# A change to a kernel

A Trainium2 kernel in raw Bass. Each change is traced through the code before it is run; then its result is given, and at the end why.

## The inputs

From the reference program:

~~~python
kernel_name = 'mk_dlrm_tower_d1_rec_r8_616f02'
~~~

The reference program's inputs, by name, type and shape:

~~~text
dense_ctx: float32 [2048, 16]
ids: int32 [2048, 40]
tbl_0: float32 [1250, 64]
tbl_1: float32 [1000, 64]
tbl_2: float32 [1250, 64]
tbl_3: float32 [125000, 64]
tbl_4: float32 [1250, 64]
tbl_5: float32 [12500, 64]
tbl_6: float32 [1000, 64]
tbl_7: float32 [1000, 64]
tbl_8: float32 [1250, 64]
tbl_9: float32 [125000, 64]
tbl_10: float32 [1250, 64]
tbl_11: float32 [125000, 64]
tbl_12: float32 [12500, 64]
tbl_13: float32 [12500, 64]
tbl_14: float32 [12500, 64]
tbl_15: float32 [1250, 64]
tbl_16: float32 [1000, 64]
tbl_17: float32 [12500, 64]
tbl_18: float32 [12500, 64]
tbl_19: float32 [1000, 64]
tbl_20: float32 [12500, 64]
tbl_21: float32 [1250, 64]
tbl_22: float32 [1000, 64]
tbl_23: float32 [1250, 64]
tbl_24: float32 [1000, 64]
tbl_25: float32 [1000, 64]
tbl_26: float32 [1000, 64]
tbl_27: float32 [1250, 64]
tbl_28: float32 [1250, 64]
tbl_29: float32 [1000, 64]
tbl_30: float32 [1000, 64]
tbl_31: float32 [1000, 64]
tbl_32: float32 [1000, 64]
tbl_33: float32 [1250, 64]
tbl_34: float32 [1250, 64]
tbl_35: float32 [1250, 64]
tbl_36: float32 [1250, 64]
tbl_37: float32 [1250, 64]
tbl_38: float32 [1000, 64]
tbl_39: float32 [1250, 64]
W_top1: float32 [796, 512]
b_top1: float32 [512]
W_top2: float32 [512, 256]
b_top2: float32 [256]
W_top3: float32 [256, 1]
L0_rec_param: float32 [64, 780, 64]
~~~

## The kernel

This version passes the check below.

~~~python
from contextlib import ExitStack
import numpy as np
import concourse.bass as bass
from concourse import mybir
F32 = mybir.dt.float32
F32R = mybir.dt.float32r
I32 = mybir.dt.int32
ALU = mybir.AluOpType
ACT = mybir.ActivationFunctionType
P = 128
FIELDS = 40
E = 64
BATCH = 2048
HALVES = 2
HALF = BATCH // HALVES
BT = HALF // P
CH = 512
NCH = HALF // CH
DENSE = 16
H1, H2 = 512, 256
TILES = [(c, k) for c in range(FIELDS) for k in range((c + 1) // 2)]
NT = len(TILES)
GROUP = 4
NG = NT // GROUP
SLOTS = 16
KT = -(-NT // (GROUP * SLOTS))
W_TILES = 4
NW = NT // W_TILES
NAT_SLOTS = 4
U_SLOTS = 2
PROD_SLOTS = 8
W_SLOTS = 2
Q_SLOTS = 2
DENSE_ROW = 104
LAST = KT - 1
DMA = 16
def pair_index(r, c):
    return r * (2 * FIELDS - 1 - r) // 2 + c - r - 1
def z_rows():
    rows = np.full((KT, P), -1)
    for i, (c, k) in enumerate(TILES):
        block, j = divmod(i, GROUP * SLOTS)
        slot, group = divmod(j, GROUP)
        for half in range(2):
            if 2 * k + half < c:
                rows[block, 32 * group + 2 * slot + half] = pair_index(2 * k + half, c)
    return rows
def build(nc, tables, ids, w_pairs, w1, b1, w2, b2, w3, dense_t, identity, selectors, out):
    assert NT % GROUP == 0 and NT % W_TILES == 0 and NT % PROD_SLOTS == 0
    assert FIELDS % NAT_SLOTS == 0 and NW % W_SLOTS == 0 and PROD_SLOTS == 2 * GROUP
    with ExitStack() as ctx:
        def sb(name, shape, dt=F32):
            return ctx.enter_context(nc.sbuf_tensor(name, shape, dt))
        def ps(name, shape):
            return ctx.enter_context(nc.psum_tensor(name, shape, F32))
        def sem(name):
            return ctx.enter_context(nc.semaphore(name))
        ids_sb = sb("ids_sb", [P, FIELDS * BT], I32)
        nat = sb("nat", [P, NAT_SLOTS, BT, 2, E])
        emb_t = sb("emb_t", [P, FIELDS // 2, HALF])
        q_hi = sb("q_hi", [P, Q_SLOTS, HALF], F32R)
        q_lo = sb("q_lo", [P, Q_SLOTS, HALF], F32R)
        w_raw = sb("w_raw", [P, W_SLOTS, W_TILES * P])
        w_parts = sb("w_parts", [P, W_SLOTS, W_TILES * P], F32R)
        prod = sb("prod", [P, PROD_SLOTS, HALF])
        z_t = sb("z_t", [P, KT, HALF])
        w1_sb = sb("w1_sb", [P, KT, H1])
        w2_sb = sb("w2_sb", [P, H1 // P, H2])
        w3_sb = sb("w3_sb", [P, H2 // P])
        b1_sb = sb("b1_sb", [P, H1 // P])
        b2_sb = sb("b2_sb", [P, H2 // P])
        ident = sb("ident", [P, P])
        sel = sb("sel", [P, SLOTS, 32])
        y_sb = sb("y_sb", [1, CH])
        h1 = [prod[:, 2 * n:2 * n + 2, :].rearrange("p a (m x) -> p (a m) x", x=CH) for n in range(NCH)]
        h2 = [prod[:, 2 * NCH + n, :].rearrange("p (m x) -> p m x", x=CH) for n in range(NCH)]
        u = ps("u", [P, U_SLOTS, NCH, CH])
        e_dup = ps("e_dup", [P, HALF])
        z_ps = ps("z_ps", [P, NCH, CH])
        u_banks = u[:, :, :, :].rearrange("p s n x -> p (s n) x")
        consts_loaded = sem("consts_loaded")
        ids_loaded = sem("ids_loaded")
        mlp_weights_loaded = sem("mlp_weights_loaded")
        dense_loaded = sem("dense_loaded")
        gathered = [sem(f"gathered_{s}") for s in range(NAT_SLOTS)]
        w_raw_loaded = [sem(f"w_raw_loaded_{s}") for s in range(W_SLOTS)]
        slot_taken = sem("slot_taken")
        transposed = sem("transposed")
        doubled = sem("doubled")
        emb_ready = sem("emb_ready")
        q_lo_ready = sem("q_lo_ready")
        w_hi_ready = sem("w_hi_ready")
        w_parts_ready = sem("w_parts_ready")
        u_ready = sem("u_ready")
        prod_ready = sem("prod_ready")
        summed = sem("summed")
        z_copied = sem("z_copied")
        pad_set = sem("pad_set")
        h1_ready = sem("h1_ready")
        h1_relu = sem("h1_relu")
        h2_ready = sem("h2_ready")
        h2_relu = sem("h2_relu")
        y_ready = sem("y_ready")
        y_copied = sem("y_copied")
        y_stored = sem("y_stored")
        block = ctx.enter_context(nc.Block())
        def first_tile(c):
            return sum((cc + 1) // 2 for cc in range(c))
        @block.sync
        def _(sp):
            sp.dma_start(ident[:], identity).then_inc(consts_loaded, DMA)
            sp.dma_start(sel[:], selectors).then_inc(consts_loaded, DMA)
            with sp.Fori(0, HALVES) as half:
                lap = half + 1
                sp.wait_ge(doubled, lap * FIELDS)
                sp.dma_start(ids_sb[:], ids[bass.ds(half, 1)].rearrange("a p n -> (a p) n")
                             ).then_inc(ids_loaded, DMA)
                for j in range(NW):
                    sp.wait_ge(w_parts_ready, lap * NW + max(j - W_SLOTS + 1, 0))
                    for part in range(2):
                        sp.dma_start(w_raw[part * E:part * E + E, j % W_SLOTS, :], w_pairs[j]
                                     ).then_inc(w_raw_loaded[j % W_SLOTS], DMA)
                    if j == 4:
                        sp.wait_ge(pad_set, 1)
                        sp.wait_ge(h1_ready, lap * (NCH * H1 // P))
                        sp.dma_start(z_t[DENSE_ROW:DENSE_ROW + DENSE, LAST, :],
                                     dense_t[:, bass.ds(half * HALF, HALF)]).then_inc(dense_loaded, DMA)
        @block.gpsimd
        def _(pool):
            with pool.Fori(0, HALVES) as half:
                lap = half + 1
                pool.wait_ge(ids_loaded, half * DMA + DMA)
                for c in range(FIELDS):
                    pool.wait_ge(transposed, lap * FIELDS + max(c - NAT_SLOTS + 1, 0))
                    pool.sem_inc(slot_taken, 1)
                    for t in range(BT):
                        col = c * BT + t
                        nc.gpsimd.indirect_dma_start(
                            out=nat[:, c % NAT_SLOTS, t, 0, :], out_offset=None, in_=tables[c],
                            in_offset=bass.IndirectOffsetOnAxis(ap=ids_sb[:, col:col + 1], axis=0),
                        ).then_inc(gathered[c % NAT_SLOTS], DMA)
        @block.scalar
        def _(act):
            act.sem_inc(doubled, FIELDS)
            act.sem_inc(emb_ready, FIELDS)
            act.sem_inc(w_hi_ready, NW)
            act.sem_inc(z_copied, KT)
            act.sem_inc(h1_relu, NCH * H1 // P)
            act.sem_inc(h2_relu, NCH * H2 // P)
            act.sem_inc(y_copied, NCH)
            act.dma_start(w1_sb[:], w1).then_inc(mlp_weights_loaded, DMA)
            act.dma_start(w2_sb[:], w2).then_inc(mlp_weights_loaded, DMA)
            act.dma_start(w3_sb[:], w3).then_inc(mlp_weights_loaded, DMA)
            act.dma_start(b1_sb[:], b1).then_inc(mlp_weights_loaded, DMA)
            act.dma_start(b2_sb[:], b2).then_inc(mlp_weights_loaded, DMA)
            act.wait_ge(pad_set, 1)
            act.wait_ge(mlp_weights_loaded, 5 * DMA)
            def double_field(half, lap, c):
                slot = c % NAT_SLOTS
                act.wait_ge(gathered[slot], (half * (FIELDS // NAT_SLOTS) + c // NAT_SLOTS + 1) * (BT * DMA))
                nc.scalar.activation(nat[:, slot, :, 1, :], nat[:, slot, :, 0, :], ACT.Copy).then_inc(doubled, 1)
            def copy_field(half, lap, c):
                act.wait_ge(transposed, lap * FIELDS + c + 1)
                if c >= 1:
                    act.wait_ge(u_ready, lap * NT + (first_tile(c - 1) if c > Q_SLOTS else 0))
                    nc.scalar.activation(q_hi[:, c % Q_SLOTS, :], e_dup[:], ACT.Copy)
                if c == 0:
                    act.wait_ge(prod_ready, lap * NT)
                rows = slice((c % 2) * E, (c % 2) * E + E)
                nc.scalar.activation(emb_t[rows, c // 2, :], e_dup[rows, :], ACT.Copy).then_inc(emb_ready, 1)
            def split_w(half, lap, j):
                act.wait_ge(w_raw_loaded[j % W_SLOTS], (half * (NW // W_SLOTS) + j // W_SLOTS + 1) * 2 * DMA)
                act.wait_ge(u_ready, lap * NT + max(j - W_SLOTS + 1, 0) * W_TILES)
                nc.scalar.activation(w_parts[:, j % W_SLOTS, :], w_raw[:, j % W_SLOTS, :], ACT.Copy
                                     ).then_inc(w_hi_ready, 1)
            def copy_z(half, lap, block_of_z):
                act.wait_ge(summed, lap * NG + min((block_of_z + 1) * SLOTS, NG))
                if block_of_z == 0:
                    act.wait_ge(h1_ready, lap * (NCH * H1 // P))
                rows = slice(0, DENSE_ROW if block_of_z == LAST else P)
                nc.scalar.activation(z_t[rows, block_of_z, :], z_ps[rows, :, :], ACT.Copy
                                     ).then_inc(z_copied, 1)
            with act.Fori(0, HALVES) as half:
                lap = half + 1
                split_w(half, lap, 0)
                for c in range(2):
                    double_field(half, lap, c)
                    copy_field(half, lap, c)
                double_field(half, lap, 2)
                for i, (c, k) in enumerate(TILES):
                    if i % W_TILES == 0 and i // W_TILES + 1 < NW:
                        split_w(half, lap, i // W_TILES + 1)
                    if k == 0 and 1 < c + 1 < FIELDS:
                        copy_field(half, lap, c + 1)
                        if c >= 1 and c + 2 < FIELDS:
                            double_field(half, lap, c + 2)
                    g, at = divmod(i, GROUP)
                    if at == 1 and g >= 1 and g % SLOTS == 0:
                        copy_z(half, lap, g // SLOTS - 1)
                copy_z(half, lap, LAST)
                for n in range(NCH):
                    for m in range(H1 // P):
                        act.wait_ge(h1_ready, lap * (NCH * H1 // P) + n * (H1 // P) + m + 1)
                        nc.scalar.activation(h1[n][:, m, :], u_banks[:, m, :], ACT.Relu, bias=b1_sb[:, m:m + 1]
                                             ).then_inc(h1_relu, 1)
                    for m in range(H2 // P):
                        act.wait_ge(h2_ready, lap * (NCH * H2 // P) + n * (H2 // P) + m + 1)
                        nc.scalar.activation(h2[n][:, m, :], e_dup[:, m * CH:m * CH + CH], ACT.Relu,
                                             bias=b2_sb[:, m:m + 1]).then_inc(h2_relu, 1)
                    act.wait_ge(y_ready, lap * NCH + n + 1)
                    nc.scalar.activation(y_sb[:, :], z_ps[0:1, n, :], ACT.Copy).then_inc(y_copied, 1)
                    act.wait_ge(y_copied, lap * NCH + n + 1)
                    act.dma_start(out[:, bass.ds(half * HALF + n * CH, CH)], y_sb[:, :]).then_inc(y_stored, DMA)
                    act.wait_ge(y_stored, (half * NCH + n + 1) * DMA)
        @block.vector
        def _(dve):
            dve.sem_inc(q_lo_ready, FIELDS - 1)
            dve.sem_inc(w_parts_ready, NW)
            dve.sem_inc(prod_ready, NT)
            nc.vector.memset(z_t[96:P, LAST, :], 0.0).then_inc(pad_set, 1)
            def lo_of_field(half, lap, c):
                dve.wait_ge(emb_ready, lap * FIELDS + c + 1)
                nc.vector.tensor_tensor(q_lo[:, c % Q_SLOTS, :], e_dup[:],
                                        q_hi[:, c % Q_SLOTS, :].bitcast(F32), ALU.subtract
                                        ).then_inc(q_lo_ready, 1)
            def lo_of_w(half, lap, j):
                dve.wait_ge(w_hi_ready, lap * NW + j + 1)
                lo = w_parts[E:P, j % W_SLOTS, :]
                nc.vector.tensor_tensor(lo, w_raw[E:P, j % W_SLOTS, :], lo.bitcast(F32), ALU.subtract
                                        ).then_inc(w_parts_ready, 1)
            with dve.Fori(0, HALVES) as half:
                lap = half + 1
                lo_of_w(half, lap, 0)
                lo_of_field(half, lap, 1)
                for i, (c, k) in enumerate(TILES):
                    if k == 0:
                        dve.wait_ge(emb_ready, lap * FIELDS + c + 1)
                    if i % GROUP == 0:
                        dve.wait_ge(summed, lap * NG + max(i // GROUP - 1, 0))
                    dve.wait_ge(u_ready, lap * NT + i + 1)
                    nc.vector.tensor_tensor(prod[:, i % PROD_SLOTS, :],
                                            u[:, i % U_SLOTS, :, :].rearrange("p n x -> p (n x)"),
                                            emb_t[:, k, :], ALU.mult).then_inc(prod_ready, 1)
                    if i % W_TILES == 0 and i // W_TILES + 1 < NW:
                        lo_of_w(half, lap, i // W_TILES + 1)
                    if k == min(1, (c + 1) // 2 - 1) and c + 1 < FIELDS:
                        lo_of_field(half, lap, c + 1)
        @block.tensor
        def _(pe):
            pe.sem_inc(transposed, FIELDS)
            pe.sem_inc(u_ready, NT)
            pe.sem_inc(summed, NG)
            pe.sem_inc(h1_ready, NCH * H1 // P)
            pe.sem_inc(h2_ready, NCH * H2 // P)
            pe.sem_inc(y_ready, NCH)
            pe.wait_ge(consts_loaded, 2 * DMA)
            def transpose_field(half, lap, c):
                slot = c % NAT_SLOTS
                pe.wait_ge(doubled, lap * FIELDS + c + 1)
                pe.wait_ge(emb_ready, lap * FIELDS + c)
                if c == 0:
                    pe.wait_ge(h2_relu, lap * (NCH * H2 // P))
                if c >= 2:
                    pe.wait_ge(q_lo_ready, lap * (FIELDS - 1) + c - 1)
                for t in range(BT):
                    mm = nc.tensor.transpose(e_dup[:, t * P:t * P + P],
                                             nat[:, slot, t, :, :].rearrange("p a e -> p (a e)"), ident[:])
                mm.then_inc(transposed, 1)
            def contract(half, lap, i):
                c, k = TILES[i]
                j, at = divmod(i, W_TILES)
                if at == 0:
                    pe.wait_ge(w_parts_ready, lap * NW + j + 1)
                if k == 0:
                    pe.wait_ge(q_lo_ready, lap * (FIELDS - 1) + c)
                pe.wait_ge(prod_ready, lap * NT + max(i - U_SLOTS + 1, 0))
                w = w_parts[:, j % W_SLOTS, at * P:at * P + P]
                for n in range(NCH):
                    cols = slice(n * CH, n * CH + CH)
                    nc.tensor.matmul(u[:, i % U_SLOTS, n, :], w, q_hi[:, c % Q_SLOTS, cols],
                                     start=True, stop=False)
                    mm = nc.tensor.matmul(u[:, i % U_SLOTS, n, :], w, q_lo[:, c % Q_SLOTS, cols],
                                          start=False, stop=True)
                mm.then_inc(u_ready, 1)
            def sum_group(half, lap, g):
                block_of_z, slot = divmod(g, SLOTS)
                pe.wait_ge(prod_ready, lap * NT + GROUP * (g + 1))
                if slot == 0:
                    pe.wait_ge(z_copied, lap * KT + block_of_z)
                    if block_of_z == 0:
                        pe.wait_ge(y_copied, lap * NCH)
                last = slot == SLOTS - 1 or g == NG - 1
                for n in range(NCH):
                    for a in range(GROUP):
                        mm = nc.tensor.matmul(z_ps[32 * a:32 * a + 32, n, :], sel[:, slot, :],
                                              prod[:, (GROUP * g + a) % PROD_SLOTS, n * CH:n * CH + CH],
                                              start=(slot == 0), stop=last)
                mm.then_inc(summed, 1)
            def mlp(half, lap):
                pe.wait_ge(mlp_weights_loaded, 5 * DMA)
                pe.wait_ge(z_copied, lap * KT + KT)
                pe.wait_ge(dense_loaded, half * DMA + DMA)
                pe.wait_ge(prod_ready, lap * NT + NT)
                pe.wait_ge(emb_ready, lap * FIELDS + FIELDS)
                for n in range(NCH):
                    cols = slice(n * CH, n * CH + CH)
                    for m in range(H1 // P):
                        if n >= 1:
                            pe.wait_ge(h1_relu, lap * (NCH * H1 // P) + (n - 1) * (H1 // P) + m + 1)
                        for j in range(KT):
                            mm = nc.tensor.matmul(u_banks[:, m, :], w1_sb[:, j, m * P:m * P + P],
                                                  z_t[:, j, cols], start=(j == 0), stop=(j == KT - 1))
                        mm.then_inc(h1_ready, 1)
                    for m in range(H2 // P):
                        if n >= 1:
                            pe.wait_ge(h2_relu, lap * (NCH * H2 // P) + (n - 1) * (H2 // P) + m + 1)
                        for j in range(H1 // P):
                            if m == 0:
                                pe.wait_ge(h1_relu, lap * (NCH * H1 // P) + n * (H1 // P) + j + 1)
                            mm = nc.tensor.matmul(e_dup[:, m * CH:m * CH + CH], w2_sb[:, j, m * P:m * P + P],
                                                  h1[n][:, j, :], start=(j == 0), stop=(j == H1 // P - 1))
                        mm.then_inc(h2_ready, 1)
                    for j in range(H2 // P):
                        pe.wait_ge(h2_relu, lap * (NCH * H2 // P) + n * (H2 // P) + j + 1)
                        mm = nc.tensor.matmul(z_ps[0:1, n, :], w3_sb[:, j:j + 1], h2[n][:, j, :],
                                              start=(j == 0), stop=(j == H2 // P - 1))
                    mm.then_inc(y_ready, 1)
            with pe.Fori(0, HALVES) as half:
                lap = half + 1
                transpose_field(half, lap, 0)
                transpose_field(half, lap, 1)
                for i, (c, k) in enumerate(TILES):
                    contract(half, lap, i)
                    if k == 0 and c + 1 < FIELDS:
                        transpose_field(half, lap, c + 1)
                    g, at = divmod(i, GROUP)
                    if at == 1 and g >= 1:
                        sum_group(half, lap, g - 1)
                sum_group(half, lap, NG - 1)
                mlp(half, lap)
def kernel(**inputs):
    import concourse.bacc as bacc
    from concourse.bass_utils import run_bass_kernel_spmd
    a = {k: np.ascontiguousarray(v) for k, v in inputs.items()}
    param = np.concatenate([a["L0_rec_param"], np.zeros((E, 1, E), np.float32)], axis=1)
    order = [pair_index(2 * k + h, c) if 2 * k + h < c else -1 for c, k in TILES for h in range(2)]
    w_pairs = param[:, order, :].reshape(E, NW, W_TILES * P).transpose(1, 0, 2)
    rows = z_rows()
    w1_ext = np.concatenate([a["W_top1"], np.zeros((1, H1), np.float32)], axis=0)
    rows[LAST, DENSE_ROW:DENSE_ROW + DENSE] = FIELDS * (FIELDS - 1) // 2 + np.arange(DENSE)
    w1 = w1_ext[rows].transpose(1, 0, 2)
    selectors = np.zeros((P, SLOTS, 32), np.float32)
    for p in range(P):
        for s in range(SLOTS):
            selectors[p, s, 2 * s + p // E] = 1.0
    arrays = {f"tbl_{c}": a[f"tbl_{c}"] for c in range(FIELDS)}
    arrays |= {
        "ids": a["ids"].reshape(HALVES, BT, P, FIELDS).transpose(0, 2, 3, 1).reshape(HALVES, P, FIELDS * BT),
        "w_pairs": w_pairs,
        "w1": w1,
        "b1": a["b_top1"].reshape(H1 // P, P).T,
        "w2": a["W_top2"].reshape(H1 // P, P, H2).transpose(1, 0, 2),
        "b2": a["b_top2"].reshape(H2 // P, P).T,
        "w3": a["W_top3"].reshape(H2 // P, P).T,
        "dense_t": a["dense_ctx"].T,
        "identity": np.eye(P, dtype=np.float32),
        "selectors": selectors,
    }
    nc = bacc.Bacc("TRN2", target_bir_lowering=False, num_devices=1)
    feeds, aps = {}, {}
    for name, array in arrays.items():
        array = np.ascontiguousarray(array)
        feeds[f"in_{name}"] = array
        aps[name] = nc.dram_tensor(f"in_{name}", array.shape, mybir.dt.from_np(array.dtype),
                                   kind="ExternalInput").ap()
    out = nc.dram_tensor("y", (1, BATCH), F32, kind="ExternalOutput").ap()
    tables = [aps.pop(f"tbl_{c}") for c in range(FIELDS)]
    build(nc, tables, out=out, **aps)
    r = run_bass_kernel_spmd(nc, [feeds], core_ids=[0])
    return r.results[0]["y"].reshape(BATCH, 1)
~~~

## The check

Each version is built for the chip and then run in the instruction-level simulator with its race detector on. The run must end, and the outputs must be finite and agree with the reference within bounds. A version can fail by a data race, a semaphore race, a deadlock, NaN or inf, wrong values, a read of memory that it has not written, or a refusal by the build. The simulator fills memory that was never written with NaN and refuses most reads of bytes that still belong to an earlier tile. The race detector takes semaphore waits and drains, with what follows from them, as order. Queue order serves between TensorE's matmuls and transposes, except in the row-tile case below; on another engine it does not order a compute instruction's write after an earlier compute instruction's read, whatever the distance. It also counts as data races, when nothing orders them, two engines on one PSUM bank and 32-partition quadrant, reads included; two matmuls from different row tiles of one tiling mode into one bank and quadrant; and two Pool instructions in which different Q7 cores both read or both write the same 16 partitions, the cores being counted from each operand's start partition. A wait on an engine's compute instruction covers its earlier compute instructions. Most reads of SBUF or PSUM bytes last written under another tensor's name are refused, padding included.

## Change 1, to the kernel above

~~~diff
--- before.py
+++ after.py
@@ -19,6 +19,7 @@
 DENSE = 16
 H1, H2 = 512, 256
 TILES = [(c, k) for c in range(FIELDS) for k in range((c + 1) // 2)]
+PAIRS = FIELDS // 2
 NT = len(TILES)
 GROUP = 4
 NG = NT // GROUP
@@ -26,11 +27,15 @@
 KT = -(-NT // (GROUP * SLOTS))
 W_TILES = 4
 NW = NT // W_TILES
-NAT_SLOTS = 4
+NAT_SLOTS = 2
 U_SLOTS = 2
 PROD_SLOTS = 8
-W_SLOTS = 2
+PAIR_LAG = 4
+RAW_SLOTS = 2
+W_SLOTS = 4
+WC = W_TILES * P // 2
 Q_SLOTS = 2
+Q_DMAS = 2
 DENSE_ROW = 104
 LAST = KT - 1
 DMA = 16
@@ -45,9 +50,9 @@
             if 2 * k + half < c:
                 rows[block, 32 * group + 2 * slot + half] = pair_index(2 * k + half, c)
     return rows
-def build(nc, tables, ids, w_pairs, w1, b1, w2, b2, w3, dense_t, identity, selectors, out):
+def build(nc, tables, ids, w_pairs, w1, b1, w2, b2, w3, dense_t, identity, shifted_ones, out):
     assert NT % GROUP == 0 and NT % W_TILES == 0 and NT % PROD_SLOTS == 0
-    assert FIELDS % NAT_SLOTS == 0 and NW % W_SLOTS == 0 and PROD_SLOTS == 2 * GROUP
+    assert PAIRS % NAT_SLOTS == 0 and NW % W_SLOTS == 0 and NW % RAW_SLOTS == 0 and PROD_SLOTS == 2 * GROUP
     with ExitStack() as ctx:
         def sb(name, shape, dt=F32):
             return ctx.enter_context(nc.sbuf_tensor(name, shape, dt))
@@ -58,9 +63,12 @@
         ids_sb = sb("ids_sb", [P, FIELDS * BT], I32)
         nat = sb("nat", [P, NAT_SLOTS, BT, 2, E])
         emb_t = sb("emb_t", [P, FIELDS // 2, HALF])
-        q_hi = sb("q_hi", [P, Q_SLOTS, HALF], F32R)
-        q_lo = sb("q_lo", [P, Q_SLOTS, HALF], F32R)
-        w_raw = sb("w_raw", [P, W_SLOTS, W_TILES * P])
+        pair_parts = sb("pair_parts", [P, 2, HALF], F32R)
+        pair_hi, pair_lo = pair_parts[:, 0, :], pair_parts[:, 1, :]
+        q_parts = sb("q_parts", [P, Q_SLOTS, 2, HALF], F32R)
+        w_raw = sb("w_raw", [P, RAW_SLOTS, WC])
+        w_hi = sb("w_hi", [P, RAW_SLOTS, WC], F32R)
+        w_lo = sb("w_lo", [P, RAW_SLOTS, WC], F32R)
         w_parts = sb("w_parts", [P, W_SLOTS, W_TILES * P], F32R)
         prod = sb("prod", [P, PROD_SLOTS, HALF])
         z_t = sb("z_t", [P, KT, HALF])
@@ -70,12 +78,12 @@
         b1_sb = sb("b1_sb", [P, H1 // P])
         b2_sb = sb("b2_sb", [P, H2 // P])
         ident = sb("ident", [P, P])
-        sel = sb("sel", [P, SLOTS, 32])
-        y_sb = sb("y_sb", [1, CH])
+        ones = sb("ones", [P, 62])
         h1 = [prod[:, 2 * n:2 * n + 2, :].rearrange("p a (m x) -> p (a m) x", x=CH) for n in range(NCH)]
+        y_row = prod[0:1, PROD_SLOTS - 1, 0:CH]
         h2 = [prod[:, 2 * NCH + n, :].rearrange("p (m x) -> p m x", x=CH) for n in range(NCH)]
         u = ps("u", [P, U_SLOTS, NCH, CH])
-        e_dup = ps("e_dup", [P, HALF])
+        e_ps = ps("e_ps", [P, HALF])
         z_ps = ps("z_ps", [P, NCH, CH])
         u_banks = u[:, :, :, :].rearrange("p s n x -> p (s n) x")
         consts_loaded = sem("consts_loaded")
@@ -83,14 +91,16 @@
         mlp_weights_loaded = sem("mlp_weights_loaded")
         dense_loaded = sem("dense_loaded")
         gathered = [sem(f"gathered_{s}") for s in range(NAT_SLOTS)]
-        w_raw_loaded = [sem(f"w_raw_loaded_{s}") for s in range(W_SLOTS)]
+        w_raw_loaded = [sem(f"w_raw_loaded_{s}") for s in range(RAW_SLOTS)]
         slot_taken = sem("slot_taken")
         transposed = sem("transposed")
-        doubled = sem("doubled")
         emb_ready = sem("emb_ready")
-        q_lo_ready = sem("q_lo_ready")
-        w_hi_ready = sem("w_hi_ready")
-        w_parts_ready = sem("w_parts_ready")
+        pair_hi_ready = sem("pair_hi_ready")
+        pair_lo_ready = sem("pair_lo_ready")
+        q_loaded = [sem(f"q_loaded_{s}") for s in range(Q_SLOTS)]
+        w_hi_placed = sem("w_hi_placed")
+        w_lo_ready = sem("w_lo_ready")
+        w_lo_placed = [sem(f"w_lo_placed_{s}") for s in range(W_SLOTS)]
         u_ready = sem("u_ready")
         prod_ready = sem("prod_ready")
         summed = sem("summed")
@@ -106,44 +116,87 @@
         block = ctx.enter_context(nc.Block())
         def first_tile(c):
             return sum((cc + 1) // 2 for cc in range(c))
+        def next_pair(i):
+            c, k = TILES[i]
+            return c // 2 + 1 if k == 0 and c < FIELDS - 2 and (c == 1 or c % 2 == 0) else 0
+        def pair_lo_at(i):
+            found = []
+            for p in range(1, PAIRS):
+                start = first_tile(2 * p - 2)
+                for n in range(NCH):
+                    at = start + max(min(PAIR_LAG + 2 * n, p - 2), 0)
+                    at -= at % 2 if at > start + 1 else 0
+                    if at == i:
+                        found.append((p, n))
+            return found
+        def q_loads(half, c):
+            a_lap = PAIRS - 1 if c % 2 == 0 else PAIRS
+            return half * a_lap + (c // 2 if c % 2 == 0 else c // 2 + 1)
         @block.sync
         def _(sp):
             sp.dma_start(ident[:], identity).then_inc(consts_loaded, DMA)
-            sp.dma_start(sel[:], selectors).then_inc(consts_loaded, DMA)
+            sp.dma_start(ones[:], shifted_ones).then_inc(consts_loaded, DMA)
+            def load_w(half, lap, j):
+                sp.wait_ge(w_lo_ready, lap * NW + max(j - RAW_SLOTS + 1, 0))
+                sp.dma_start(w_raw[:, j % RAW_SLOTS, :], w_pairs[j]).then_inc(w_raw_loaded[j % RAW_SLOTS], DMA)
+            def place_w_lo(half, lap, j):
+                sp.wait_ge(w_lo_ready, lap * NW + j + 1)
+                for part in range(2):
+                    sp.dma_start(w_parts[E:P, j % W_SLOTS, part * WC:part * WC + WC].bitcast(F32),
+                                 w_lo[part * E:part * E + E, j % RAW_SLOTS, :].bitcast(F32)
+                                 ).then_inc(w_lo_placed[j % W_SLOTS], DMA)
+            def load_q(half, lap, c):
+                if c == 1:
+                    sp.wait_ge(pair_lo_ready, lap + 1)
+                elif c % 2 == 1:
+                    sp.wait_ge(u_ready, lap * NT + first_tile(c - 1))
+                else:
+                    sp.wait_ge(prod_ready, lap * NT + max(first_tile(c - 1), 1))
+                own = slice((c % 2) * E, (c % 2) * E + E)
+                for to in range(2):
+                    sp.dma_start(q_parts[to * E:to * E + E, c % Q_SLOTS, :, :].bitcast(F32),
+                                 pair_parts[own, :, :].bitcast(F32)).then_inc(q_loaded[c % Q_SLOTS], DMA)
             with sp.Fori(0, HALVES) as half:
                 lap = half + 1
-                sp.wait_ge(doubled, lap * FIELDS)
-                sp.dma_start(ids_sb[:], ids[bass.ds(half, 1)].rearrange("a p n -> (a p) n")
-                             ).then_inc(ids_loaded, DMA)
-                for j in range(NW):
-                    sp.wait_ge(w_parts_ready, lap * NW + max(j - W_SLOTS + 1, 0))
-                    for part in range(2):
-                        sp.dma_start(w_raw[part * E:part * E + E, j % W_SLOTS, :], w_pairs[j]
-                                     ).then_inc(w_raw_loaded[j % W_SLOTS], DMA)
-                    if j == 4:
-                        sp.wait_ge(pad_set, 1)
-                        sp.wait_ge(h1_ready, lap * (NCH * H1 // P))
-                        sp.dma_start(z_t[DENSE_ROW:DENSE_ROW + DENSE, LAST, :],
-                                     dense_t[:, bass.ds(half * HALF, HALF)]).then_inc(dense_loaded, DMA)
+                for j in range(RAW_SLOTS):
+                    load_w(half, lap, j)
+                for j in range(RAW_SLOTS):
+                    place_w_lo(half, lap, j)
+                    load_w(half, lap, j + RAW_SLOTS)
+                load_q(half, lap, 1)
+                for i, (c, k) in enumerate(TILES):
+                    j, at = divmod(i, W_TILES)
+                    if at == 0 and j + RAW_SLOTS < NW:
+                        place_w_lo(half, lap, j + RAW_SLOTS)
+                    if at == 0 and j + 2 * RAW_SLOTS < NW:
+                        load_w(half, lap, j + 2 * RAW_SLOTS)
+                    if k == 0 and c + 1 < FIELDS:
+                        load_q(half, lap, c + 1)
         @block.gpsimd
         def _(pool):
             with pool.Fori(0, HALVES) as half:
                 lap = half + 1
+                pool.wait_ge(transposed, lap * PAIRS)
+                pool.dma_start(ids_sb[:], ids[bass.ds(half, 1)].rearrange("a p n -> (a p) n")
+                               ).then_inc(ids_loaded, DMA)
                 pool.wait_ge(ids_loaded, half * DMA + DMA)
                 for c in range(FIELDS):
-                    pool.wait_ge(transposed, lap * FIELDS + max(c - NAT_SLOTS + 1, 0))
-                    pool.sem_inc(slot_taken, 1)
+                    p = c // 2
+                    slot = p % NAT_SLOTS
+                    if c % 2 == 0:
+                        pool.wait_ge(transposed, lap * PAIRS + max(p - NAT_SLOTS + 1, 0))
+                        pool.sem_inc(slot_taken, 1)
                     for t in range(BT):
                         col = c * BT + t
                         nc.gpsimd.indirect_dma_start(
-                            out=nat[:, c % NAT_SLOTS, t, 0, :], out_offset=None, in_=tables[c],
+                            out=nat[:, slot, t, c % 2, :], out_offset=None, in_=tables[c],
                             in_offset=bass.IndirectOffsetOnAxis(ap=ids_sb[:, col:col + 1], axis=0),
-                        ).then_inc(gathered[c % NAT_SLOTS], DMA)
+                        ).then_inc(gathered[slot], DMA)
         @block.scalar
         def _(act):
-            act.sem_inc(doubled, FIELDS)
-            act.sem_inc(emb_ready, FIELDS)
-            act.sem_inc(w_hi_ready, NW)
+            act.sem_inc(emb_ready, PAIRS)
+            act.sem_inc(pair_hi_ready, PAIRS)
+            act.sem_inc(w_hi_placed, NW)
             act.sem_inc(z_copied, KT)
             act.sem_inc(h1_relu, NCH * H1 // P)
             act.sem_inc(h2_relu, NCH * H2 // P)
@@ -155,24 +208,25 @@
             act.dma_start(b2_sb[:], b2).then_inc(mlp_weights_loaded, DMA)
             act.wait_ge(pad_set, 1)
             act.wait_ge(mlp_weights_loaded, 5 * DMA)
-            def double_field(half, lap, c):
-                slot = c % NAT_SLOTS
-                act.wait_ge(gathered[slot], (half * (FIELDS // NAT_SLOTS) + c // NAT_SLOTS + 1) * (BT * DMA))
-                nc.scalar.activation(nat[:, slot, :, 1, :], nat[:, slot, :, 0, :], ACT.Copy).then_inc(doubled, 1)
-            def copy_field(half, lap, c):
-                act.wait_ge(transposed, lap * FIELDS + c + 1)
-                if c >= 1:
-                    act.wait_ge(u_ready, lap * NT + (first_tile(c - 1) if c > Q_SLOTS else 0))
-                    nc.scalar.activation(q_hi[:, c % Q_SLOTS, :], e_dup[:], ACT.Copy)
-                if c == 0:
+            def copy_pair(half, lap, p):
+                act.wait_ge(transposed, lap * PAIRS + p + 1)
+                if p == 0:
                     act.wait_ge(prod_ready, lap * NT)
-                rows = slice((c % 2) * E, (c % 2) * E + E)
-                nc.scalar.activation(emb_t[rows, c // 2, :], e_dup[rows, :], ACT.Copy).then_inc(emb_ready, 1)
+                nc.scalar.activation(emb_t[:, p, :], e_ps[:], ACT.Copy).then_inc(emb_ready, 1)
+                if p >= 1:
+                    for c in (2 * p - 2, 2 * p - 1):
+                        if c > 0:
+                            act.wait_ge(q_loaded[c % Q_SLOTS], q_loads(half, c) * Q_DMAS * DMA)
+                nc.scalar.activation(pair_hi, e_ps[:], ACT.Copy).then_inc(pair_hi_ready, 1)
             def split_w(half, lap, j):
-                act.wait_ge(w_raw_loaded[j % W_SLOTS], (half * (NW // W_SLOTS) + j // W_SLOTS + 1) * 2 * DMA)
+                raw = w_raw[:, j % RAW_SLOTS, :]
+                act.wait_ge(w_raw_loaded[j % RAW_SLOTS], (half * (NW // RAW_SLOTS) + j // RAW_SLOTS + 1) * DMA)
+                nc.scalar.activation(w_hi[:, j % RAW_SLOTS, :], raw, ACT.Copy)
                 act.wait_ge(u_ready, lap * NT + max(j - W_SLOTS + 1, 0) * W_TILES)
-                nc.scalar.activation(w_parts[:, j % W_SLOTS, :], w_raw[:, j % W_SLOTS, :], ACT.Copy
-                                     ).then_inc(w_hi_ready, 1)
+                for part in range(2):
+                    ins = nc.scalar.activation(w_parts[0:E, j % W_SLOTS, part * WC:part * WC + WC],
+                                               raw[part * E:part * E + E, :], ACT.Copy)
+                ins.then_inc(w_hi_placed, 1)
             def copy_z(half, lap, block_of_z):
                 act.wait_ge(summed, lap * NG + min((block_of_z + 1) * SLOTS, NG))
                 if block_of_z == 0:
@@ -182,20 +236,18 @@
                                      ).then_inc(z_copied, 1)
             with act.Fori(0, HALVES) as half:
                 lap = half + 1
-                split_w(half, lap, 0)
-                for c in range(2):
-                    double_field(half, lap, c)
-                    copy_field(half, lap, c)
-                double_field(half, lap, 2)
+                act.dma_start(z_t[DENSE_ROW:DENSE_ROW + DENSE, LAST, :],
+                              dense_t[:, bass.ds(half * HALF, HALF)]).then_inc(dense_loaded, DMA)
+                for j in range(RAW_SLOTS):
+                    split_w(half, lap, j)
+                copy_pair(half, lap, 0)
                 for i, (c, k) in enumerate(TILES):
-                    if i % W_TILES == 0 and i // W_TILES + 1 < NW:
-                        split_w(half, lap, i // W_TILES + 1)
-                    if k == 0 and 1 < c + 1 < FIELDS:
-                        copy_field(half, lap, c + 1)
-                        if c >= 1 and c + 2 < FIELDS:
-                            double_field(half, lap, c + 2)
+                    if i % W_TILES == 0 and i // W_TILES + RAW_SLOTS < NW:
+                        split_w(half, lap, i // W_TILES + RAW_SLOTS)
+                    if next_pair(i):
+                        copy_pair(half, lap, next_pair(i))
                     g, at = divmod(i, GROUP)
-                    if at == 1 and g >= 1 and g % SLOTS == 0:
+                    if at == 3 and g >= 1 and g % SLOTS == 0:
                         copy_z(half, lap, g // SLOTS - 1)
                 copy_z(half, lap, LAST)
                 for n in range(NCH):
@@ -205,103 +257,111 @@
                                              ).then_inc(h1_relu, 1)
                     for m in range(H2 // P):
                         act.wait_ge(h2_ready, lap * (NCH * H2 // P) + n * (H2 // P) + m + 1)
-                        nc.scalar.activation(h2[n][:, m, :], e_dup[:, m * CH:m * CH + CH], ACT.Relu,
+                        nc.scalar.activation(h2[n][:, m, :], e_ps[:, m * CH:m * CH + CH], ACT.Relu,
                                              bias=b2_sb[:, m:m + 1]).then_inc(h2_relu, 1)
                     act.wait_ge(y_ready, lap * NCH + n + 1)
-                    nc.scalar.activation(y_sb[:, :], z_ps[0:1, n, :], ACT.Copy).then_inc(y_copied, 1)
+                    nc.scalar.activation(y_row, z_ps[0:1, n, :], ACT.Copy).then_inc(y_copied, 1)
                     act.wait_ge(y_copied, lap * NCH + n + 1)
-                    act.dma_start(out[:, bass.ds(half * HALF + n * CH, CH)], y_sb[:, :]).then_inc(y_stored, DMA)
+                    act.dma_start(out[:, bass.ds(half * HALF + n * CH, CH)], y_row).then_inc(y_stored, DMA)
                     act.wait_ge(y_stored, (half * NCH + n + 1) * DMA)
         @block.vector
         def _(dve):
-            dve.sem_inc(q_lo_ready, FIELDS - 1)
-            dve.sem_inc(w_parts_ready, NW)
+            dve.sem_inc(pair_lo_ready, 1)
+            dve.sem_inc(w_lo_ready, NW)
             dve.sem_inc(prod_ready, NT)
             nc.vector.memset(z_t[96:P, LAST, :], 0.0).then_inc(pad_set, 1)
-            def lo_of_field(half, lap, c):
-                dve.wait_ge(emb_ready, lap * FIELDS + c + 1)
-                nc.vector.tensor_tensor(q_lo[:, c % Q_SLOTS, :], e_dup[:],
-                                        q_hi[:, c % Q_SLOTS, :].bitcast(F32), ALU.subtract
-                                        ).then_inc(q_lo_ready, 1)
+            def lo_of_pair(half, lap, p, n):
+                if n == 0:
+                    dve.wait_ge(pair_hi_ready, lap * PAIRS + p + 1)
+                cols = slice(n * CH, n * CH + CH)
+                ins = nc.vector.tensor_tensor(pair_lo[:, cols], emb_t[:, p, cols], pair_hi[:, cols].bitcast(F32),
+                                              ALU.subtract)
+                if p == 0 and n == NCH - 1:
+                    ins.then_inc(pair_lo_ready, 1)
             def lo_of_w(half, lap, j):
-                dve.wait_ge(w_hi_ready, lap * NW + j + 1)
-                lo = w_parts[E:P, j % W_SLOTS, :]
-                nc.vector.tensor_tensor(lo, w_raw[E:P, j % W_SLOTS, :], lo.bitcast(F32), ALU.subtract
-                                        ).then_inc(w_parts_ready, 1)
+                dve.wait_ge(w_hi_placed, lap * NW + j + 1)
+                if j >= RAW_SLOTS:
+                    i = j - RAW_SLOTS
+                    dve.wait_ge(w_lo_placed[i % W_SLOTS], (half * (NW // W_SLOTS) + i // W_SLOTS + 1) * 2 * DMA)
+                nc.vector.tensor_tensor(w_lo[:, j % RAW_SLOTS, :], w_raw[:, j % RAW_SLOTS, :],
+                                        w_hi[:, j % RAW_SLOTS, :].bitcast(F32), ALU.subtract
+                                        ).then_inc(w_lo_ready, 1)
             with dve.Fori(0, HALVES) as half:
                 lap = half + 1
-                lo_of_w(half, lap, 0)
-                lo_of_field(half, lap, 1)
+                for j in range(RAW_SLOTS):
+                    lo_of_w(half, lap, j)
+                for n in range(NCH):
+                    lo_of_pair(half, lap, 0, n)
                 for i, (c, k) in enumerate(TILES):
+                    for p, n in pair_lo_at(i):
+                        lo_of_pair(half, lap, p, n)
                     if k == 0:
-                        dve.wait_ge(emb_ready, lap * FIELDS + c + 1)
+                        dve.wait_ge(emb_ready, lap * PAIRS + c // 2 + 1)
                     if i % GROUP == 0:
                         dve.wait_ge(summed, lap * NG + max(i // GROUP - 1, 0))
                     dve.wait_ge(u_ready, lap * NT + i + 1)
                     nc.vector.tensor_tensor(prod[:, i % PROD_SLOTS, :],
                                             u[:, i % U_SLOTS, :, :].rearrange("p n x -> p (n x)"),
                                             emb_t[:, k, :], ALU.mult).then_inc(prod_ready, 1)
-                    if i % W_TILES == 0 and i // W_TILES + 1 < NW:
-                        lo_of_w(half, lap, i // W_TILES + 1)
-                    if k == min(1, (c + 1) // 2 - 1) and c + 1 < FIELDS:
-                        lo_of_field(half, lap, c + 1)
+                    if i % W_TILES == 1 and i // W_TILES + RAW_SLOTS < NW:
+                        lo_of_w(half, lap, i // W_TILES + RAW_SLOTS)
         @block.tensor
         def _(pe):
-            pe.sem_inc(transposed, FIELDS)
+            pe.sem_inc(transposed, PAIRS)
             pe.sem_inc(u_ready, NT)
             pe.sem_inc(summed, NG)
             pe.sem_inc(h1_ready, NCH * H1 // P)
             pe.sem_inc(h2_ready, NCH * H2 // P)
             pe.sem_inc(y_ready, NCH)
             pe.wait_ge(consts_loaded, 2 * DMA)
-            def transpose_field(half, lap, c):
-                slot = c % NAT_SLOTS
-                pe.wait_ge(doubled, lap * FIELDS + c + 1)
-                pe.wait_ge(emb_ready, lap * FIELDS + c)
-                if c == 0:
+            def transpose_pair(half, lap, p):
+                slot = p % NAT_SLOTS
+                pe.wait_ge(gathered[slot], (half * (PAIRS // NAT_SLOTS) + p // NAT_SLOTS + 1) * (2 * BT * DMA))
+                pe.wait_ge(pair_hi_ready, lap * PAIRS + p)
+                if p == 0:
                     pe.wait_ge(h2_relu, lap * (NCH * H2 // P))
-                if c >= 2:
-                    pe.wait_ge(q_lo_ready, lap * (FIELDS - 1) + c - 1)
                 for t in range(BT):
-                    mm = nc.tensor.transpose(e_dup[:, t * P:t * P + P],
+                    mm = nc.tensor.transpose(e_ps[:, t * P:t * P + P],
                                              nat[:, slot, t, :, :].rearrange("p a e -> p (a e)"), ident[:])
                 mm.then_inc(transposed, 1)
             def contract(half, lap, i):
                 c, k = TILES[i]
                 j, at = divmod(i, W_TILES)
                 if at == 0:
-                    pe.wait_ge(w_parts_ready, lap * NW + j + 1)
+                    pe.wait_ge(w_hi_placed, lap * NW + j + 1)
+                    pe.wait_ge(w_lo_placed[j % W_SLOTS], (half * (NW // W_SLOTS) + j // W_SLOTS + 1) * 2 * DMA)
                 if k == 0:
-                    pe.wait_ge(q_lo_ready, lap * (FIELDS - 1) + c)
+                    pe.wait_ge(q_loaded[c % Q_SLOTS], q_loads(half, c) * Q_DMAS * DMA)
                 pe.wait_ge(prod_ready, lap * NT + max(i - U_SLOTS + 1, 0))
                 w = w_parts[:, j % W_SLOTS, at * P:at * P + P]
                 for n in range(NCH):
                     cols = slice(n * CH, n * CH + CH)
-                    nc.tensor.matmul(u[:, i % U_SLOTS, n, :], w, q_hi[:, c % Q_SLOTS, cols],
+                    nc.tensor.matmul(u[:, i % U_SLOTS, n, :], w, q_parts[:, c % Q_SLOTS, 0, cols],
                                      start=True, stop=False)
-                    mm = nc.tensor.matmul(u[:, i % U_SLOTS, n, :], w, q_lo[:, c % Q_SLOTS, cols],
+                    mm = nc.tensor.matmul(u[:, i % U_SLOTS, n, :], w, q_parts[:, c % Q_SLOTS, 1, cols],
                                           start=False, stop=True)
                 mm.then_inc(u_ready, 1)
-            def sum_group(half, lap, g):
+            def sum_group(half, lap, g, n):
                 block_of_z, slot = divmod(g, SLOTS)
-                pe.wait_ge(prod_ready, lap * NT + GROUP * (g + 1))
-                if slot == 0:
+                if n == 0:
+                    pe.wait_ge(prod_ready, lap * NT + GROUP * (g + 1))
+                if n == 0 and slot == 0:
                     pe.wait_ge(z_copied, lap * KT + block_of_z)
                     if block_of_z == 0:
                         pe.wait_ge(y_copied, lap * NCH)
                 last = slot == SLOTS - 1 or g == NG - 1
-                for n in range(NCH):
-                    for a in range(GROUP):
-                        mm = nc.tensor.matmul(z_ps[32 * a:32 * a + 32, n, :], sel[:, slot, :],
-                                              prod[:, (GROUP * g + a) % PROD_SLOTS, n * CH:n * CH + CH],
-                                              start=(slot == 0), stop=last)
-                mm.then_inc(summed, 1)
+                for a in range(GROUP):
+                    mm = nc.tensor.matmul(z_ps[32 * a:32 * a + 32, n, :], ones[:, 30 - 2 * slot:62 - 2 * slot],
+                                          prod[:, (GROUP * g + a) % PROD_SLOTS, n * CH:n * CH + CH],
+                                          start=(slot == 0), stop=last)
+                if n == NCH - 1:
+                    mm.then_inc(summed, 1)
             def mlp(half, lap):
                 pe.wait_ge(mlp_weights_loaded, 5 * DMA)
                 pe.wait_ge(z_copied, lap * KT + KT)
                 pe.wait_ge(dense_loaded, half * DMA + DMA)
                 pe.wait_ge(prod_ready, lap * NT + NT)
-                pe.wait_ge(emb_ready, lap * FIELDS + FIELDS)
+                pe.wait_ge(pair_hi_ready, lap * PAIRS + PAIRS)
                 for n in range(NCH):
                     cols = slice(n * CH, n * CH + CH)
                     for m in range(H1 // P):
@@ -317,7 +377,7 @@
                         for j in range(H1 // P):
                             if m == 0:
                                 pe.wait_ge(h1_relu, lap * (NCH * H1 // P) + n * (H1 // P) + j + 1)
-                            mm = nc.tensor.matmul(e_dup[:, m * CH:m * CH + CH], w2_sb[:, j, m * P:m * P + P],
+                            mm = nc.tensor.matmul(e_ps[:, m * CH:m * CH + CH], w2_sb[:, j, m * P:m * P + P],
                                                   h1[n][:, j, :], start=(j == 0), stop=(j == H1 // P - 1))
                         mm.then_inc(h2_ready, 1)
                     for j in range(H2 // P):
@@ -327,16 +387,17 @@
                     mm.then_inc(y_ready, 1)
             with pe.Fori(0, HALVES) as half:
                 lap = half + 1
-                transpose_field(half, lap, 0)
-                transpose_field(half, lap, 1)
+                transpose_pair(half, lap, 0)
                 for i, (c, k) in enumerate(TILES):
                     contract(half, lap, i)
-                    if k == 0 and c + 1 < FIELDS:
-                        transpose_field(half, lap, c + 1)
+                    if next_pair(i):
+                        transpose_pair(half, lap, next_pair(i))
                     g, at = divmod(i, GROUP)
-                    if at == 1 and g >= 1:
-                        sum_group(half, lap, g - 1)
-                sum_group(half, lap, NG - 1)
+                    g, at = divmod(i, GROUP)
+                    if at % 2 == 1 and g >= 1:
+                        sum_group(half, lap, g - 1, at // 2)
+                for n in range(NCH):
+                    sum_group(half, lap, NG - 1, n)
                 mlp(half, lap)
 def kernel(**inputs):
     import concourse.bacc as bacc
@@ -344,15 +405,13 @@
     a = {k: np.ascontiguousarray(v) for k, v in inputs.items()}
     param = np.concatenate([a["L0_rec_param"], np.zeros((E, 1, E), np.float32)], axis=1)
     order = [pair_index(2 * k + h, c) if 2 * k + h < c else -1 for c, k in TILES for h in range(2)]
-    w_pairs = param[:, order, :].reshape(E, NW, W_TILES * P).transpose(1, 0, 2)
+    w_pairs = param[:, order, :].reshape(E, NW, 2, WC).transpose(1, 2, 0, 3).reshape(NW, P, WC)
     rows = z_rows()
     w1_ext = np.concatenate([a["W_top1"], np.zeros((1, H1), np.float32)], axis=0)
     rows[LAST, DENSE_ROW:DENSE_ROW + DENSE] = FIELDS * (FIELDS - 1) // 2 + np.arange(DENSE)
     w1 = w1_ext[rows].transpose(1, 0, 2)
-    selectors = np.zeros((P, SLOTS, 32), np.float32)
-    for p in range(P):
-        for s in range(SLOTS):
-            selectors[p, s, 2 * s + p // E] = 1.0
+    shifted_ones = np.zeros((P, 62), np.float32)
+    shifted_ones[:E, 30] = shifted_ones[E:, 31] = 1.0
     arrays = {f"tbl_{c}": a[f"tbl_{c}"] for c in range(FIELDS)}
     arrays |= {
         "ids": a["ids"].reshape(HALVES, BT, P, FIELDS).transpose(0, 2, 3, 1).reshape(HALVES, P, FIELDS * BT),
@@ -364,7 +423,7 @@
         "w3": a["W_top3"].reshape(H2 // P, P).T,
         "dense_t": a["dense_ctx"].T,
         "identity": np.eye(P, dtype=np.float32),
-        "selectors": selectors,
+        "shifted_ones": shifted_ones,
     }
     nc = bacc.Bacc("TRN2", target_bir_lowering=False, num_devices=1)
     feeds, aps = {}, {}
~~~

### Trace

1. The hunks, in order.
- Constants: `PAIRS` = 20, `NAT_SLOTS` 4→2, `RAW_SLOTS` = 2, `W_SLOTS` 2→4, `WC` = 256, `PAIR_LAG` = 4, `Q_DMAS` = 2.
- Buffers: `pair_parts`, `q_parts`, `w_hi`, `w_lo` and `ones` are new. `w_raw` is packed. `y_sb` becomes `y_row` inside `prod`, `e_dup` becomes `e_ps`.
- Semaphores: `pair_hi_ready`, `pair_lo_ready`, `q_loaded[2]`, `w_hi_placed`, `w_lo_ready` and `w_lo_placed[4]` are new. `doubled`, `q_lo_ready`, `w_hi_ready` and `w_parts_ready` are gone.
- SP: now runs `load_w`, `place_w_lo` and `load_q` in a tile loop. The ids load moves to Pool, the dense load to ACT.
- Pool: gathers field pairs into `nat[:, slot, t, c % 2, :]`.
- ACT: `copy_pair`, and `split_w` two ahead.
- DVE: `lo_of_pair`, and `lo_of_w` after tiles with i % 4 == 1.
- PE: `transpose_pair`, a `contract` that waits on DMA placement, and `sum_group` split by n.
- Host: the layout of `w_pairs`, and `shifted_ones`.

2. Sizes. NT = 2·(1+…+19)+20 = 400, NG = NW = 100, KT = 7. SBUF bytes per partition: ids 1280, nat 8192, emb_t 81920, pair_parts 8192, q_parts 16384, w_raw + w_hi + w_lo 6144, w_parts 8192, prod 32768, z_t 28672, w1 14336, w2 4096, w3 + b1 + b2 32, ident 512, ones 248. The sum is 210968. The Trainium skill's SBUF page gives about 208 KiB usable, so about 1,800 bytes remain. PSUM is u 4 banks, e_ps 2, z_ps 2, which makes 8. It fits.

3. Layout of the weights. Partition `part*E + e`, column x of `w_pairs[j]` is row e, column `part*WC + x` of the batch. `split_w` puts the rounded value in `w_parts[0:E, …, part*WC:…]`, and `place_w_lo` puts the remainder in `w_parts[E:P, …]` at the same columns. Both halves of `q_parts` take the same 64 rows, `own`, so the product is (hi + lo)·q as before. `ones[:, 30-2*slot:62-2*slot]` puts column 30 at 2·slot and column 31 at 2·slot+1, which equals the old selector; slot 15 starts at 0 and slot 0 ends at 62. These values agree.

4. Operands. `lo_of_pair` and `lo_of_w` have both SBUF inputs starting at partition 0. `split_w` with part 1 reads from partition 64 and writes from 0, both quadrant starts. The DMAs bitcast both sides to F32, so they do not cast. No refusal appears here.

5. The dense load moved to ACT. Question: can it hit `z_t` while the previous half's matmuls read it? ACT issues it after `act.wait_ge(pad_set, 1)` in half 0. In half 1 it follows the `h1_ready` waits of both n, the last one being `lap*8 + 8`, so the `z_t` matmuls are complete. It is closed by that wait.

6. Buffer reuse among the first weights. `load_w(2)` overwrites `w_raw[0]` after `w_lo_ready` ≥ 101. `lo_of_w(0)` had waited for `w_hi_placed` ≥ 101, so the ACT reads of that slot are over too. `split_w(2)` writes `w_hi[0]` after `w_raw_loaded[0]` ≥ 32, which follows `lo_of_w(0)`. `lo_of_w(2)` would wait for `w_lo_placed[0]` ≥ 32 before overwriting `w_lo[0]`. These are ordered.

7. Pair 0, lap 1. Pool passes `transposed` ≥ 20 on the initial increment, loads ids and gathers fields 0 and 1 into slot 0, and fields 2 and 3 into slot 1. `transpose_pair(0)` waits for `gathered[0]` ≥ 256, the full count of 16 DMAs. ACT `copy_pair(0)` raises `emb_ready` and `pair_hi_ready` to 21. DVE runs `lo_of_w(0)`, `lo_of_w(1)` and `lo_of_pair(0, 0..1)`, bringing `w_lo_ready` to 102 and `pair_lo_ready` to 2. The SP prologue then passes: `place_w_lo(0)` at 101, `load_w(2)` at 101, `place_w_lo(1)` at 102, `load_w(3)` at 102, `load_q(1)` at `pair_lo_ready` ≥ 2.

8. Tile 0 = (1, 0). PE `contract(0)` waits for `w_hi_placed` ≥ 101, `w_lo_placed[0]` ≥ 32 and `q_loaded[1]` ≥ 32; all are met. `next_pair(0)` = 1, so `transpose_pair(1)` follows with `pair_hi_ready` ≥ 21. ACT runs `split_w(2)`, whose wait on `u_ready` is the base 400, and then `copy_pair(1)`, whose only load wait is c = 1. `pair_hi_ready` becomes 22. DVE at i = 0 runs both halves of `lo_of_pair(1, …)`, then multiplies tile 0, so `prod_ready` = 401. At i = 0, 0 % 4 is not 1, so no `lo_of_w` is issued and `w_lo_ready` stays 102.

9. SP at i = 0, in code order. `at == 0 and j + RAW_SLOTS < NW` holds with j = 0, so `place_w_lo(half, lap, 2)` comes first: `sp.wait_ge(w_lo_ready, lap * NW + j + 1)` is ≥ 103. Only after it and `load_w(4)`, also ≥ 103, comes `load_q(half, lap, 2)`. Question: who raises `w_lo_ready` to 103, and does that need `load_q(2)`?

10. The third `lo_of_w` is `lo_of_w(2)`. On DVE it is issued under `if i % W_TILES == 1`, first at i = 1, after the multiply of tile 1. Before that multiply stands `dve.wait_ge(u_ready, lap * NT + i + 1)` = 402, which only `contract(1)` provides. Tile 1 is (2, 0), so `contract(1)` executes `pe.wait_ge(q_loaded[c % Q_SLOTS], q_loads(half, c) * Q_DMAS * DMA)`: slot 0, q_loads(0, 2) = 0·19 + 1 = 1, value 32. `q_loaded[0]` is raised only by `load_q` of an even c, and the first such call is `load_q(2)` of step 9. There is no `load_q(0)` and no initial increment. It stands at 0.

11. The cycle: SP waits for `w_lo_ready` 103; DVE must first finish tile 1; tile 1 waits for `contract(1)`; PE waits for `q_loaded[0]` 32; that load sits behind SP's own wait. A second link has the same root: `pair_lo_at(1)` gives pair 2 (start = first_tile(2) = 1, offset 0), so DVE first waits for `pair_hi_ready` ≥ 23. That needs `transpose_pair(2)`, which PE issues after `contract(1)`. Could another engine increment around it? Pool and ACT touch neither `w_lo_ready` nor `q_loaded`. The wait is taken by the SP sequencer before the later DMA is issued, so the load cannot overtake it.

12. The remaining places, briefly. `load_q(2p)` waits for `prod_ready` = first_tile(2p−1), and `lo_of_pair(p)` is placed no later than the last tile of column 2p−2, so the low part is ready. `pair_hi` is overwritten only after both `q_loaded` waits. `y_row` is in slot 7 of `prod`, while h1 and h2 occupy slots 0–5, and `y_stored` is awaited before ACT goes on. No race is found ahead of the stop at tile 1.

13. Weighing. The numbers, space and early orderings hold. The cycle at tile 1 of lap 1 does not depend on timing, since every count in it is fixed. The run is expected to stop with SP at `w_lo_ready` 102 of 103, PE at `q_loaded[0]` 0 of 32 and DVE behind pair 2. The forecast is a deadlock.

Verdict before the run: it deadlocks (chance of passing: 3 in 100).

### Result

The version deadlocked.

~~~text
DeadlockException: Deadlock detected!
simulate(): machine quiescent with 8 timeline(s) still parked — deadlock:
  Core 0: DVE waits for ACT, ACT waits for PE, PE waits for SP, SP waits for DVE.
  The program has branches, so an instruction said to be still to come may never run.
  Core 0: DVE is stuck at I-3471 (TensorTensor, kernel.py:277): pair_hi_ready (Sem111) is 22 and must be >= 23. ACT I-2073 (Activation, kernel.py:220) adds 1 on each pass of its loop, and ACT is stuck in that loop at I-2100; 19 more instructions would add to it.
  Core 0: ACT is stuck at I-2100 (Activation, kernel.py:215): transposed (Sem109) is 22 and must be >= 23. PE I-5971 (Matmult, kernel.py:324) adds 1 on each pass of its loop, and PE is stuck in that loop at I-6023; 19 more instructions would add to it.
  Core 0: PE is stuck at I-6023 (EventSemaphore, just before kernel.py:339): q_loaded_0 (Sem113) is 0 and must be >= 32. SP I-98 (DMACopy, kernel.py:157) would add 16, but comes 4 instructions after I-89, where SP is stuck; 37 more instructions would add to it.
  Core 0: SP is stuck at I-89 (DMACopy, kernel.py:145): w_lo_ready (Sem116) is 102 and must be >= 103. DVE I-3443 (TensorTensor, kernel.py:286) adds 1 on each pass of its loop, and DVE is stuck in that loop at I-3471; 99 more instructions would add to it.
  Core 0: PL is stuck at I-1189 (EventSemaphore, just before kernel.py:191): transposed (Sem109) is 22 and must be >= 23. PE I
~~~

## Trying a fix

Step 11 found this cycle: SP at w_lo_ready 102 of 103, PE at q_loaded_0 0 of 32, DVE behind pair 2. A repair must let both load_q(2) and load_q(3) precede that wait, since copy_pair(2) awaits columns 2 and 3; hence at == 2.

~~~diff
--- before.py
+++ after.py
@@ -167,7 +167,7 @@
                 for i, (c, k) in enumerate(TILES):
                     j, at = divmod(i, W_TILES)
-                    if at == 0 and j + RAW_SLOTS < NW:
+                    if at == 2 and j + RAW_SLOTS < NW:
                         place_w_lo(half, lap, j + RAW_SLOTS)
-                    if at == 0 and j + 2 * RAW_SLOTS < NW:
+                    if at == 2 and j + 2 * RAW_SLOTS < NW:
                         load_w(half, lap, j + 2 * RAW_SLOTS)
                     if k == 0 and c + 1 < FIELDS:
~~~

At tile 4j + 2 SP has issued every load_q that tile 4j + 1 and its pair remainders need, so lo_of_w(j + 2) can run. Batch j + 2 is still placed six tiles before its first use, and counts, buffers and space stay the same. Reuse of w_raw, w_lo and w_parts keeps its waits. The remaining risk is a later race or semaphore fault that the early stop hid; the orderings traced through both halves show none. Chance of passing: 86 in 100.

The patched version passed the check.

The run confirms that tile 1's cycle is gone and that both halves finish; the patched version was not run on a chip. The patch cures the fault: the weight placement starts two tiles later, leaving six tiles of lead instead of eight. "A repair must let both" is too strong: `lo_of_w` after the multiply at `i % W_TILES == 0` would also break the cycle (not run). The two guards were tested only together.

## Why change 1 failed

The deciding rule comes from the code: each engine's stream takes its waits in order, so a wait whose producer needs a later DMA of the same stream never ends. Before the change, SP carried no q loads: ACT and DVE wrote `q_hi` and `q_lo` themselves, so nothing that raised `w_parts_ready` in a lap needed a load behind SP's wait for it. A chip would hang on the same waits.

The trace in hindsight. The verdict was right. Steps 9 to 11 decided it, and the message bears them out.

Step 11 says "Pool and ACT touch neither `w_lo_ready` nor `q_loaded`". ACT waits on `q_loaded` in `copy_pair`; it never increments it.

Step 12 says "placed no later than the last tile of column 2p−2". For p = 1, column 0 has no tiles: the low part runs at tile 0, in column 1, and `max(first_tile(c - 1), 1)` makes the wait 1, not first_tile(1) = 0. It also says "only after both `q_loaded` waits". Pair 1 has one such wait; pair 0 has none and uses `prod_ready`.

To carry over. When one engine issues work for several streams in program order, check for each wait whether its producer needs, through the other engines, a transfer or an increment that comes later on that same engine; run the first tiles by hand with the semaphore counts.
